# A change to a kernel

A Trainium2 kernel in Tile for eight cores. Each change is traced through the code before it is run; then its result is given, and at the end why.

## The inputs

From the reference program:

~~~python
kernel_name = 'mk_seq_preln_d1_jaxref_r8_8da034'
_drawn_inputs = setup_float32
def setup_float32(seed: int=0):
    np.random.seed(seed)
    _w = jnp.asarray
    def _L0_attn_setup():
        import jax, jax.numpy as jnp
        import numpy as np
        import math
        NUM_HEADS = 8
        EMB = 128
        HEAD_DIM = 128
        B, T = (1, 512)
        def sinusoidal_pe(T, d, dtype=jnp.float32):
            pos = jnp.arange(T, dtype=dtype)[:, None]
            inv_freq = jnp.exp(-math.log(10000.0) * jnp.arange(0, d, 2, dtype=dtype) / d)
            ang = pos * inv_freq[None, :]
            pe = jnp.zeros((T, d), dtype=dtype)
            pe = pe.at[:, 0::2].set(jnp.sin(ang))
            pe = pe.at[:, 1::2].set(jnp.cos(ang))
            return pe
        key = jax.random.key(0)
        ks = jax.random.split(key, 6)
        s = lambda fan_in: 1.0 / math.sqrt(fan_in)
        x = jax.random.normal(ks[0], (B, T, EMB), dtype=jnp.float32)
        Wq = jax.random.normal(ks[1], (EMB, NUM_HEADS * HEAD_DIM), dtype=jnp.float32) * s(EMB)
        bq = jax.random.normal(ks[2], (NUM_HEADS * HEAD_DIM,), dtype=jnp.float32) * s(EMB)
        Wkv = jax.random.normal(ks[3], (EMB, 2 * HEAD_DIM), dtype=jnp.float32) * s(EMB)
        bkv = jax.random.normal(ks[4], (2 * HEAD_DIM,), dtype=jnp.float32) * s(EMB)
        Wo = jax.random.normal(ks[5], (NUM_HEADS * HEAD_DIM, EMB), dtype=jnp.float32) * s(NUM_HEADS * HEAD_DIM)
        return {'x': x, 'Wq': Wq, 'bq': bq, 'Wkv': Wkv, 'bkv': bkv, 'Wo': Wo}
    _L0_attn_in = _L0_attn_setup()
    def _L0_ffn_setup():
        import jax, jax.numpy as jnp
        import numpy as np
        NUM_EXPERTS_TOTAL = 9
        TOP_K = 2
        key = jax.random.key(0)
        k0, k1, k2, k3, k4 = jax.random.split(key, 5)
        B, S, H, I = (2, 256, 128, 352)
        E = NUM_EXPERTS_TOTAL
        x = jax.random.normal(k0, (B, S, H), dtype=jnp.float32)
        Wr = jax.random.normal(k1, (H, E), dtype=jnp.float32) * 0.02
        Wg = jax.random.normal(k2, (E, H, I), dtype=jnp.float32) * 0.02
        Wu = jax.random.normal(k3, (E, H, I), dtype=jnp.float32) * 0.02
        Wd = jax.random.normal(k4, (E, I, H), dtype=jnp.float32) * 0.02
        return {'x': x, 'Wr': Wr, 'Wg': Wg, 'Wu': Wu, 'Wd': Wd}
    _L0_ffn_in = _L0_ffn_setup()
    _d = {'L0_attn_x': _L0_attn_in['x'], 'L0_attn_Wq': _L0_attn_in['Wq'], 'L0_attn_bq': _L0_attn_in['bq'], 'L0_attn_Wkv': _L0_attn_in['Wkv'], 'L0_attn_bkv': _L0_attn_in['bkv'], 'L0_attn_Wo': _L0_attn_in['Wo'], 'L0_ffn_Wr': _L0_ffn_in['Wr'], 'L0_ffn_Wg': _L0_ffn_in['Wg'], 'L0_ffn_Wu': _L0_ffn_in['Wu'], 'L0_ffn_Wd': _L0_ffn_in['Wd']}
    _x0 = _d['L0_attn_x']
    _d['L0_attn_x'] = jax.random.normal(jax.random.fold_in(jax.random.key(0), 1), (8, 512, 128), dtype=_x0.dtype)
    del _x0
    return _d
def setup_float32(seed=0):
    import zlib
    import numpy as np
    out = dict(_drawn_inputs(seed))
    spreads = {}
    factors = {'L0_attn_bq': 2.984,
     'L0_ffn_Wr': 8.0,
     'L0_ffn_Wg': 8.0,
     'L0_ffn_Wu': 8.0,
     'L0_ffn_Wd': 8.0}
    for name, (base, spread) in spreads.items():
        noise = np.random.default_rng([zlib.crc32(name.encode()), seed]).standard_normal(out[name].shape)
        drawn = base * np.exp(spread * noise) if base else spread * noise
        out[name] = jnp.asarray(drawn.astype(out[name].dtype))
    for name, factor in factors.items():
        out[name] = (out[name] * factor).astype(out[name].dtype)
    return out
def setup_inputs():
    return {k: jnp.asarray(v).astype(jnp.bfloat16) for k, v in setup_float32(0).items()}
~~~

## The kernel

This version passes the check below.

~~~python
import math
from contextlib import ExitStack
import numpy as np
import concourse.bass as bass
from concourse import mybir
F32 = mybir.dt.float32
BF = mybir.dt.bfloat16
FH = mybir.dt.float16
ACT = mybir.ActivationFunctionType
ALU = mybir.AluOpType
AX = mybir.AxisListType
T, E, H, NE, I = 512, 128, 8, 9, 352
NT = T // 128
SCALE = 1.0 / math.sqrt(128)
SHIFT = 6.0
ORDER = [3, 2, 1, 0]
LAG = 4
NWARM = 14
def input_shard_spec():
    return {"L0_attn_x": (("core_a", "core_b", "hbm"), None, None)}
def _pe_table():
    pos = np.arange(T, dtype=np.float64)[:, None]
    f = np.exp(-math.log(10000.0) * np.arange(0, E, 2, dtype=np.float64) / E)
    pe = np.zeros((T, E), np.float64)
    pe[:, 0::2] = np.sin(pos * f)
    pe[:, 1::2] = np.cos(pos * f)
    return np.ascontiguousarray(pe.T).astype(np.float16)
class Flow:
    def __init__(self):
        self.t = 0.0
        self.due = []
    def flush(self, upto):
        while self.due and self.due[0][0] <= upto:
            _, stages = self.due.pop(0)
            self.run(stages)
    def run(self, stages):
        cost, fn = stages[0][1:3]
        fn()
        self.t += cost
        if len(stages) > 1:
            self.side(stages[1:])
    def side(self, stages):
        self.due.append((self.t + stages[0][0], stages))
        self.due.sort(key=lambda d: d[0])
    def main(self, cost, fn):
        self.flush(self.t)
        fn()
        self.t += cost
def kernel(tc, ins, outs):
    nc = tc.nc
    x, out = ins["L0_attn_x"], outs[0]
    Wq, bq, Wkv, bkv, Wo = (ins["L0_attn_" + n] for n in ("Wq", "bq", "Wkv", "bkv", "Wo"))
    Wr, Wg, Wu, Wd = (ins["L0_ffn_" + n] for n in ("Wr", "Wg", "Wu", "Wd"))
    ident_d = nc.inline_tensor(np.eye(128, dtype=np.float16), "ident")
    pe_d = nc.inline_tensor(_pe_table(), "pet")
    sel = np.zeros((128, NE, 128), np.float16)
    for e in range(NE):
        sel[e, e, :] = 1
    sel_d = nc.inline_tensor(sel, "sel")
    with ExitStack() as st:
        cp = st.enter_context(tc.sbuf_pool(name="const", bufs=1))
        sp = st.enter_context(tc.sbuf_pool(name="small", bufs=4))
        wp = st.enter_context(tc.sbuf_pool(name="work", bufs=4))
        nc.scalar.preload_act_table_set("exp_and_others")
        xt = cp.tile([128, NT, E], BF, name="xt")
        xr = x[0].rearrange("(t p) e -> p t e", p=128)
        nc.sync.dma_start(out=xt[:, 0:2], in_=xr[:, 0:2])
        nc.scalar.dma_start(out=xt[:, 2:4], in_=xr[:, 2:4])
        ident = cp.tile([128, 128], FH, name="identt")
        nc.sync.dma_start(out=ident[:], in_=ident_d[:, :])
        wkv = cp.tile([128, 256], BF, name="wkv")
        nc.scalar.dma_start(out=wkv[:], in_=Wkv[:, :])
        wq = cp.tile([128, 1024], BF, name="wq")
        nc.sync.dma_start(out=wq[:], in_=Wq[:, :])
        brow = cp.tile([10, 128], BF, name="brow")
        nc.scalar.dma_start(out=brow[0:8, :], in_=bq.rearrange("(h d) -> h d", d=128))
        nc.sync.dma_start(out=brow[8:10, :], in_=bkv.rearrange("(h d) -> h d", d=128))
        pet = cp.tile([128, T], FH, name="pett")
        nc.scalar.dma_start(out=pet[:], in_=pe_d[:, :])
        wo = cp.tile([128, H, E], BF, name="wo")
        nc.sync.dma_start(out=wo[:], in_=Wo.rearrange("(h d) e -> d h e", d=128))
        wr = cp.tile([128, NE], BF, name="wr")
        nc.sync.dma_start(out=wr[:], in_=Wr[:, :])
        selt = cp.tile([128, NE, 128], FH, name="selt")
        nc.sync.dma_start(out=selt[:], in_=sel_d[:, :, :])
        wg = cp.tile([128, NE, 384], BF, name="wg")
        wu = cp.tile([128, NE, 384], BF, name="wu")
        wd = cp.tile([128, NE, 3, E], BF, name="wd")
        for e0 in range(0, NE, 3):
            nc.sync.dma_start(out=wg[:, e0:e0 + 3, 0:I], in_=Wg[e0:e0 + 3].rearrange("e h i -> h e i"))
            nc.sync.dma_start(out=wu[:, e0:e0 + 3, 0:I], in_=Wu[e0:e0 + 3].rearrange("e h i -> h e i"))
        nc.sync.dma_start(out=wd[:, :, 0, :], in_=Wd[:, 0:128, :].rearrange("e i h -> i e h"))
        nc.sync.dma_start(out=wd[:, :, 1, :], in_=Wd[:, 128:256, :].rearrange("e i h -> i e h"))
        nc.sync.dma_start(out=wd[0:96, :, 2, :], in_=Wd[:, 256:352, :].rearrange("e i h -> i e h"))
        warm = cp.tile([128, 512], BF, name="warm")
        nc.vector.memset(warm[:], 0.0)
        mhalf = cp.tile([128, 4], F32, name="mhalf")
        nc.gpsimd.memset(mhalf[:], -0.5)
        vwo = cp.tile([128, NT, H, 129], FH, name="vwo")
        nc.gpsimd.memset(vwo[:, :, :, 128:129], 1.0)
        nc.gpsimd.memset(wg[:, :, I:384], 0.0)
        nc.gpsimd.memset(wu[:, :, I:384], 0.0)
        nc.gpsimd.memset(wd[96:128, :, 2, :], 0.0)
        cwT = cp.tile([128, T], FH, name="cwT")
        nc.gpsimd.memset(cwT[:], 0.0)
        def rstd(var, n):
            ve = sp.tile([128, n], F32, name="bve%d" % n)
            nc.vector.tensor_scalar(ve[:], var, 1e-5, None, op0=ALU.add)
            rs = sp.tile([128, n], F32, name="brs%d" % n)
            nc.gpsimd.tensor_tensor(rs[:], ve[:], mhalf[:, 0:n], op=ALU.pow)
            return rs
        xn = cp.tile([128, NT, E], FH, name="xn")
        xnT = cp.tile([128, T], FH, name="xnT")
        kT = cp.tile([128, T], FH, name="kT")
        vT = cp.tile([128, T], FH, name="vT")
        qT = cp.tile([128, H, T], FH, name="qT")
        bT = cp.tile([128, 10], F32, name="bT")
        identb = cp.tile([128, 128], BF, name="identb")
        x1p = cp.tile([128, NT, E], F32, name="x1p")
        x2 = cp.tile([128, NT, E], FH, name="x2")
        x2T = cp.tile([128, T], FH, name="x2T")
        lrec = cp.tile([128, NT, H], F32, name="lrec")
        cw = cp.tile([128, NT, NE], FH, name="cw")
        of = cp.tile([128, NT, E], BF, name="of")
        every = cp.tile([128, NT, 8, E], BF, name="every")
        pp = st.enter_context(tc.psum_pool(name="ps", bufs=1))
        TAGS = {"mm": 3, "po0": 1, "po1": 1, "po2": 1, "ch": 2}
        def bank(tag, name, dt=F32):
            return pp.tile([128, 512 if dt == F32 else 1024], dt, name=name, tag=tag, bufs=TAGS[tag])
        fl = Flow()
        eng = mybir.EngineType
        ms = tc.manual_schedule(engines={eng.PE, eng.Activation})
        st.enter_context(ms)
        pwm = bank("mm", "pwm")
        for _ in range(NWARM):
            nc.tensor.matmul(pwm[:], warm[:, 0:128], warm[:], start=True, stop=True)
        mvs = []
        for t in range(NT):
            stt = sp.tile([128, 6], F32, name="bst")
            nc.vector.bn_stats(stt[:], xt[:, t, :])
            if t % 2 == 0:
                mv = sp.tile([128, 2, 2], F32, name="bmv")
                mvs.append(mv)
            nc.vector.bn_aggr(mv[:, t % 2, :], stt[:])
        for g in range(2):
            rs = rstd(mvs[g][:, :, 1], 2)
            for t in (2 * g, 2 * g + 1):
                nc.vector.tensor_scalar(xn[:, t, :], xt[:, t, :], mvs[g][:, t % 2, 0:1], rs[:, t % 2:t % 2 + 1],
                                        op0=ALU.subtract, op1=ALU.mult)
            pt = bank("ch", "pt", FH)
            for t in (2 * g, 2 * g + 1):
                nc.tensor.transpose(pt[:, (t % 2) * 128:(t % 2) * 128 + 128], xn[:, t, :], ident[:])
            (nc.vector.tensor_copy if g else nc.scalar.copy)(xnT[:, g * 256:(g + 1) * 256], pt[:, 0:256])
        nc.vector.tensor_copy(identb[:], ident[:])
        pb = bank("po2", "pb", BF)
        nc.tensor.transpose(pb[:, 0:10], brow[:], identb[0:10, 0:10])
        nc.vector.tensor_copy(bT[:], pb[:, 0:10])
        def kproj(tag):
            pk = bank(tag, "pk")
            nc.tensor.matmul(pk[:], wkv[:, 0:128], xnT[:], start=True, stop=True)
            nc.vector.scalar_tensor_tensor(kT[:], pk[:], bT[:, 8:9], pet[:], op0=ALU.add, op1=ALU.add)
        def vproj(tag):
            pv = bank(tag, "pv")
            nc.tensor.matmul(pv[:], wkv[:, 128:256], xnT[:], start=True, stop=True)
            nc.scalar.activation(vT[:], pv[:], ACT.Identity, bias=bT[:, 9:10])
        def qproj(h, tag):
            pq = bank(tag, "pq")
            if h % 2 == 1:
                nc.tensor.matmul(pq[:], wq[:, h * 128:(h + 1) * 128], xnT[:], start=True, stop=True)
                nc.vector.scalar_tensor_tensor(qT[:, h, :], pq[:], bT[:, h:h + 1], pet[:], op0=ALU.add, op1=ALU.add)
            else:
                nc.tensor.matmul(pq[:], ident[:], pet[:], start=True, stop=False)
                nc.tensor.matmul(pq[:], wq[:, h * 128:(h + 1) * 128], xnT[:], start=False, stop=True)
                nc.scalar.activation(qT[:, h, :], pq[:], ACT.Identity, bias=bT[:, h:h + 1])
        def vwoproj(t, hh, tag, on_act):
            pw = bank(tag, "pw")
            nc.tensor.matmul(pw[:], vT[:, t * 128:(t + 1) * 128],
                             wo[:, hh * 4:hh * 4 + 4, :].rearrange("p h e -> p (h e)"), start=True, stop=True)
            (nc.scalar.copy if on_act else nc.vector.tensor_copy)(
                vwo[:, t, hh * 4:hh * 4 + 4, 0:128], pw[:].rearrange("p (h e) -> p h e", e=128))
        pTs, pos = {}, {}
        def score(i, hh, kt):
            ps = bank("mm", "ps")
            pT = wp.tile([128, 4, 128], FH, name="pT", bufs=9)
            pTs[i, hh, kt] = pT
            nc.tensor.matmul(ps[:], kT[:, kt * 128:(kt + 1) * 128],
                             qT[:, hh * 4:hh * 4 + 4, i * 128:(i + 1) * 128], start=True, stop=True)
            nc.scalar.activation(pT[:].rearrange("p h q -> p (h q)"), ps[:], ACT.Exp, bias=-SHIFT, scale=SCALE)
            if kt == i:
                nc.gpsimd.affine_select(pT[:], pT[:], pattern=[[0, 4], [1, 128]], compare_op=ALU.is_ge,
                                        fill=0.0, base=0, channel_multiplier=-1)
        def pv(i, hh, kt, first, last):
            if i not in pos:
                pos[i] = [bank("po%d" % b, "po%d" % b) for b in range(3)]
            po, pT = pos[i], pTs.pop((i, hh, kt))
            for h in range(hh * 4, hh * 4 + 4):
                c = (h % 3) * 129
                nc.tensor.matmul(po[h // 3][:, c:c + 129], pT[:, h - hh * 4, :], vwo[:, kt, h, :],
                                 start=(first and h % 3 == 0), stop=last, skip_group_check=True)
        oscs = {}
        def norm(i, b, n):
            if i not in oscs:
                oscs[i] = wp.tile([128, H, E], FH, name="osc", bufs=2)
            v = pos[i][b][:, 0:387].rearrange("p (h c) -> p h c", c=129)[:, 0:n, :]
            nc.vector.reciprocal(lrec[:, i, b * 3:b * 3 + n], v[:, :, 128])
            nc.vector.tensor_tensor(oscs[i][:, b * 3:b * 3 + n, :], v[:, :, 0:128],
                                    lrec[:, i, b * 3:b * 3 + n].unsqueeze(2).to_broadcast([128, n, 128]), op=ALU.mult)
        def chain(i):
            S = {}
            def headsum():
                px = S["px"] = bank("ch", "px")
                nc.tensor.matmul(px[:, 0:128], identb[:], xt[:, i, :], start=True, stop=False)
                for h in range(H):
                    nc.tensor.matmul(px[:, 0:128], ident[:], oscs[i][:, h, :], start=False, stop=(h == H - 1))
                stt = sp.tile([128, 6], F32, name="bst")
                nc.vector.bn_stats(stt[:], px[:, 0:128])
                mv = sp.tile([128, 2], F32, name="bmv2")
                nc.vector.bn_aggr(mv[:], stt[:])
                rs = rstd(mv[:, 1:2], 1)
                nc.vector.tensor_scalar(x2[:, i, :], px[:, 0:128], mv[:, 0:1], rs[:], op0=ALU.subtract, op1=ALU.mult)
            def tr():
                nc.scalar.copy(x1p[:, i, :], S["px"][:, 0:128])
                pt = S["pt"] = bank("ch", "pt2", FH)
                nc.tensor.transpose(pt[:, 0:128], x2[:, i, :], ident[:])
                nc.vector.tensor_copy(x2T[:, i * 128:(i + 1) * 128], pt[:, 0:128])
            def logits():
                pl = bank("ch", "pl")
                nc.tensor.matmul(pl[:, 0:NE], x2T[:, i * 128:(i + 1) * 128], wr[:], start=True, stop=True)
                lg = S["lg"] = sp.tile([128, NE], F32, name="lg")
                nc.vector.tensor_copy(lg[:], pl[:, 0:NE])
                mx = S["mx"] = sp.tile([128, 8], F32, name="mx")
                nc.vector.max(mx[:], lg[:])
                d = S["d"] = sp.tile([128, 1], F32, name="d")
                nc.vector.tensor_scalar(d[:], mx[:, 0:1], mx[:, 1:2], None, op0=ALU.subtract)
            def top2():
                lg, mx = S["lg"], S["mx"]
                th = sp.tile([128, 1], F32, name="th")
                nc.scalar.activation(th[:], S["d"][:], ACT.Tanh, scale=0.5)
                w2 = sp.tile([128, 1], F32, name="w2")
                nc.vector.tensor_scalar(w2[:], th[:], -0.5, 0.5, op0=ALU.mult, op1=ALU.add)
                a = sp.tile([128, NE], F32, name="a")
                nc.vector.tensor_scalar(a[:], lg[:], mx[:, 0:1], th[:], op0=ALU.is_ge, op1=ALU.mult)
                b = sp.tile([128, NE], F32, name="b")
                nc.vector.tensor_scalar(b[:], lg[:], mx[:, 1:2], w2[:], op0=ALU.is_ge, op1=ALU.mult)
                nc.vector.tensor_add(cw[:, i, :], a[:], b[:])
            def cwt():
                pc = bank("ch", "pc", FH)
                nc.tensor.transpose(pc[0:NE, 0:128], cw[:, i, :], ident[:])
                nc.vector.tensor_copy(cwT[0:NE, i * 128:(i + 1) * 128], pc[0:NE, 0:128])
            fl.side([(1.5, 0.6, headsum), (2.2, 0.07, tr), (0.7, 0.04, logits), (0.8, 0, top2), (1.2, 0.07, cwt, i)])
        units = []
        for i in ORDER:
            for hh in range(2):
                s = [(i, hh, kt) for kt in range(i, -1, -1)]
                units.append((s, s if i == 0 else [s[1], s[0]] + s[2:]))
        S = [u for s, _ in units[0:4] + units[6:8] + units[4:6] for u in s]
        P = []
        for _, p in units:
            for n, u in enumerate(p):
                P.append((u, n == 0, n == len(p) - 1))
        def emit_pv():
            (i, hh, kt), first, last = P.pop(0)
            fl.main(0.53, lambda: pv(i, hh, kt, first, last))
            if last:
                if hh == 0:
                    norm(i, 0, 3)
                else:
                    norm(i, 1, 3)
                    norm(i, 2, 2)
                    chain(i)
        def emit_s():
            if S:
                u = S.pop(0)
                fl.main(0.263, lambda: score(*u))
        kproj("mm")
        qproj(0, "po0")
        qproj(1, "mm")
        qproj(2, "po1")
        qproj(3, "po2")
        vproj("ch")
        emit_s()
        vwoproj(3, 0, "po0", False)
        vwoproj(2, 0, "ch", True)
        emit_s()
        qproj(4, "po1")
        qproj(5, "po2")
        vwoproj(1, 0, "ch", False)
        emit_s()
        qproj(6, "po0")
        qproj(7, "ch")
        vwoproj(0, 0, "po1", False)
        emit_s()
        vwoproj(3, 1, "po2", False)
        vwoproj(2, 1, "ch", True)
        emit_pv()
        vwoproj(1, 1, "ch", False)
        emit_s()
        emit_pv()
        vwoproj(0, 1, "ch", True)
        while P:
            emit_s()
            emit_pv()
        nc.scalar.preload_act_table_set("silu_and_others")
        xss, hds, pouts = {}, {}, {}
        gb = [0]
        def bcast(i, e0):
            if e0 == 0:
                xss[i] = wp.tile([128, NE, 128], FH, name="xs", bufs=2)
            pbc = bank("mm", "pbc")
            for e in range(e0, e0 + 3):
                nc.tensor.matmul(pbc[:, (e - e0) * 128:(e - e0 + 1) * 128], selt[:, e, :], cwT[:, i * 128:(i + 1) * 128],
                                 start=(e == e0), stop=True, skip_group_check=True)
            nc.vector.tensor_tensor(xss[i][:, e0:e0 + 3, :], pbc[:, 0:384].rearrange("p (e t) -> p e t", t=128),
                                    x2T[:, i * 128:(i + 1) * 128].unsqueeze(1).to_broadcast([128, 3, 128]), op=ALU.mult)
        def gateup(i, e):
            pg = bank("po%d" % (gb[0] % 2), "pg")
            gb[0] += 1
            pu = bank("mm", "pu")
            for c in range(3):
                nc.tensor.matmul(pg[:, c * 128:(c + 1) * 128], wg[:, e, c * 128:(c + 1) * 128], x2T[:, i * 128:(i + 1) * 128],
                                 start=(c == 0), stop=True, skip_group_check=True)
            for c in range(3):
                nc.tensor.matmul(pu[:, c * 128:(c + 1) * 128], wu[:, e, c * 128:(c + 1) * 128], xss[i][:, e, :],
                                 start=(c == 0), stop=True, skip_group_check=True)
            sg = wp.tile([128, 384], BF, name="sg", bufs=6)
            nc.scalar.activation(sg[:], pg[:, 0:384], ACT.Silu)
            hd = hds[i, e] = wp.tile([128, 384], BF, name="hd", bufs=7)
            if e % 4 == 1:
                uc = wp.tile([128, 384], BF, name="uc")
                nc.scalar.copy(uc[:], pu[:, 0:384])
                nc.gpsimd.tensor_tensor(hd[:], sg[:], uc[:], op=ALU.mult)
            else:
                nc.vector.tensor_mul(hd[:], sg[:], pu[:, 0:384])
        def down(i, e):
            if not pouts:
                pouts[0] = bank("po2", "pout")
            hd = hds.pop((i, e))
            po = pouts[0][:, i * 128:(i + 1) * 128]
            for c in range(3):
                nc.tensor.matmul(po, hd[:, c * 128:(c + 1) * 128], wd[:, e, c, :],
                                 start=(e == 0 and c == 0), stop=(e == NE - 1 and c == 2), skip_group_check=True)
            if e == NE - 1:
                k = ORDER.index(i)
                nc.vector.tensor_add(of[:, i, :], po, x1p[:, i, :])
                cc.remote_dma_broadcast_einops(every[:, i], of[:, i, :], remote_sem=cc.sems[k], repeat="R p f -> S p R f")
        with tc.collective(replica_groups=[list(range(8))], shared_outs=[every[:]], sems=NT) as cc:
            steps = [(i, e) for i in ORDER for e in range(NE)]
            for e0 in (0, 3, 6):
                fl.main(0.2, lambda: bcast(ORDER[0], e0))
            for n in range(len(steps) + LAG):
                if n < len(steps):
                    i, e = steps[n]
                    k = ORDER.index(i)
                    fl.main(0.4, lambda: gateup(i, e))
                    if k + 1 < NT and e >= 5 and e < 8:
                        if e == 5:
                            while any(True for d in fl.due if d[1][-1][3] == ORDER[k + 1]):
                                fl.flush(fl.due[0][0])
                        fl.main(0.2, lambda: bcast(ORDER[k + 1], (e - 5) * 3))
                if n >= LAG:
                    fl.main(0.2, lambda: down(*steps[n - LAG]))
            for k, i in enumerate(ORDER):
                cc.wait_inc(cc.sems[k], 16, acquire=[every[:, i]])
                nc.sync.dma_start(out=out[:, i * 128:(i + 1) * 128, :].rearrange("r p e -> p r e"), in_=every[:, i])
~~~

## The check

Each version is built for the chip and then run in the instruction-level simulator with its race detector on. The run must end, and the outputs must be finite and agree with the reference within bounds. A version can fail by a data race, a semaphore race, a deadlock, NaN or inf, wrong values, a read of memory that it has not written, or a refusal by the build. The simulator fills memory that was never written with NaN and refuses most reads of bytes that still belong to an earlier tile. Tile gives a tile its slot at its first write; tiles of one tag take their slots in the order in which the code first writes them, while other ready work may be reordered; a deadlock over slots is found when the kernel is built.

## Change 1, to the kernel above

~~~diff
--- before.py
+++ after.py
@@ -28,22 +28,19 @@
 class Flow:
     def __init__(self):
         self.t = 0.0
+        self.n = 0
         self.due = []
-    def flush(self, upto):
-        while self.due and self.due[0][0] <= upto:
-            _, stages = self.due.pop(0)
-            self.run(stages)
-    def run(self, stages):
-        cost, fn = stages[0][1:3]
+    def at(self, delay, fn, cost=0.0):
+        self.n += 1
+        self.due.append((self.t + delay, self.n, fn, cost))
+        self.due.sort(key=lambda d: d[:2])
+    def step(self):
+        when, _, fn, cost = self.due.pop(0)
         fn()
         self.t += cost
-        if len(stages) > 1:
-            self.side(stages[1:])
-    def side(self, stages):
-        self.due.append((self.t + stages[0][0], stages))
-        self.due.sort(key=lambda d: d[0])
     def main(self, cost, fn):
-        self.flush(self.t)
+        while self.due and self.due[0][0] <= self.t:
+            self.step()
         fn()
         self.t += cost
 def kernel(tc, ins, outs):
@@ -81,6 +78,8 @@
         nc.sync.dma_start(out=wo[:], in_=Wo.rearrange("(h d) e -> d h e", d=128))
         wr = cp.tile([128, NE], BF, name="wr")
         nc.sync.dma_start(out=wr[:], in_=Wr[:, :])
+        wrh = cp.tile([128, NE], BF, name="wrh")
+        nc.gpsimd.tensor_scalar(wrh[:], wr[:], 0.5, None, op0=ALU.mult)
         selt = cp.tile([128, NE, 128], FH, name="selt")
         nc.sync.dma_start(out=selt[:], in_=sel_d[:, :, :])
         wg = cp.tile([128, NE, 384], BF, name="wg")
@@ -129,7 +128,7 @@
             return pp.tile([128, 512 if dt == F32 else 1024], dt, name=name, tag=tag, bufs=TAGS[tag])
         fl = Flow()
         eng = mybir.EngineType
-        ms = tc.manual_schedule(engines={eng.PE, eng.Activation})
+        ms = tc.manual_schedule(engines={eng.PE, eng.Activation, eng.DVE})
         st.enter_context(ms)
         pwm = bank("mm", "pwm")
         for _ in range(NWARM):
@@ -198,56 +197,73 @@
                 nc.tensor.matmul(po[h // 3][:, c:c + 129], pT[:, h - hh * 4, :], vwo[:, kt, h, :],
                                  start=(first and h % 3 == 0), stop=last, skip_group_check=True)
         oscs = {}
-        def norm(i, b, n):
+        def norm(i, b, n, on_act=False):
             if i not in oscs:
                 oscs[i] = wp.tile([128, H, E], FH, name="osc", bufs=2)
             v = pos[i][b][:, 0:387].rearrange("p (h c) -> p h c", c=129)[:, 0:n, :]
             nc.vector.reciprocal(lrec[:, i, b * 3:b * 3 + n], v[:, :, 128])
-            nc.vector.tensor_tensor(oscs[i][:, b * 3:b * 3 + n, :], v[:, :, 0:128],
-                                    lrec[:, i, b * 3:b * 3 + n].unsqueeze(2).to_broadcast([128, n, 128]), op=ALU.mult)
+            if on_act:
+                for h in range(n):
+                    nc.scalar.activation(oscs[i][:, b * 3 + h, :], v[:, h, 0:128], ACT.Copy,
+                                         scale=lrec[:, i, b * 3 + h:b * 3 + h + 1])
+            else:
+                nc.vector.tensor_tensor(oscs[i][:, b * 3:b * 3 + n, :], v[:, :, 0:128],
+                                        lrec[:, i, b * 3:b * 3 + n].unsqueeze(2).to_broadcast([128, n, 128]), op=ALU.mult)
+        chained = set()
         def chain(i):
+            q = slice(i * 128, (i + 1) * 128)
             S = {}
             def headsum():
                 px = S["px"] = bank("ch", "px")
                 nc.tensor.matmul(px[:, 0:128], identb[:], xt[:, i, :], start=True, stop=False)
                 for h in range(H):
                     nc.tensor.matmul(px[:, 0:128], ident[:], oscs[i][:, h, :], start=False, stop=(h == H - 1))
+                fl.at(0.7, stats)
+            def stats():
                 stt = sp.tile([128, 6], F32, name="bst")
-                nc.vector.bn_stats(stt[:], px[:, 0:128])
-                mv = sp.tile([128, 2], F32, name="bmv2")
+                nc.vector.bn_stats(stt[:], S["px"][:, 0:128])
+                mv = S["mv"] = sp.tile([128, 2], F32, name="bmv2")
                 nc.vector.bn_aggr(mv[:], stt[:])
-                rs = rstd(mv[:, 1:2], 1)
-                nc.vector.tensor_scalar(x2[:, i, :], px[:, 0:128], mv[:, 0:1], rs[:], op0=ALU.subtract, op1=ALU.mult)
+                S["rs"] = rstd(mv[:, 1:2], 1)
+                fl.at(1.3, normx)
+            def normx():
+                nc.vector.tensor_scalar(x2[:, i, :], S["px"][:, 0:128], S["mv"][:, 0:1], S["rs"][:],
+                                        op0=ALU.subtract, op1=ALU.mult)
+                fl.at(0.4, tr, 0.07)
             def tr():
                 nc.scalar.copy(x1p[:, i, :], S["px"][:, 0:128])
                 pt = S["pt"] = bank("ch", "pt2", FH)
                 nc.tensor.transpose(pt[:, 0:128], x2[:, i, :], ident[:])
-                nc.vector.tensor_copy(x2T[:, i * 128:(i + 1) * 128], pt[:, 0:128])
+                fl.at(0.2, trc)
+            def trc():
+                nc.vector.tensor_copy(x2T[:, q], S["pt"][:, 0:128])
+                fl.at(0.3, logits, 0.02)
             def logits():
-                pl = bank("ch", "pl")
-                nc.tensor.matmul(pl[:, 0:NE], x2T[:, i * 128:(i + 1) * 128], wr[:], start=True, stop=True)
-                lg = S["lg"] = sp.tile([128, NE], F32, name="lg")
-                nc.vector.tensor_copy(lg[:], pl[:, 0:NE])
+                pl = S["pl"] = bank("ch", "pl")
+                nc.tensor.matmul(pl[:, 0:NE], x2T[:, q], wrh[:], start=True, stop=True)
+                fl.at(0.2, top2)
+            def top2():
+                pl = S["pl"][:, 0:NE]
                 mx = S["mx"] = sp.tile([128, 8], F32, name="mx")
-                nc.vector.max(mx[:], lg[:])
-                d = S["d"] = sp.tile([128, 1], F32, name="d")
-                nc.vector.tensor_scalar(d[:], mx[:, 0:1], mx[:, 1:2], None, op0=ALU.subtract)
-            def top2():
-                lg, mx = S["lg"], S["mx"]
-                th = sp.tile([128, 1], F32, name="th")
-                nc.scalar.activation(th[:], S["d"][:], ACT.Tanh, scale=0.5)
-                w2 = sp.tile([128, 1], F32, name="w2")
-                nc.vector.tensor_scalar(w2[:], th[:], -0.5, 0.5, op0=ALU.mult, op1=ALU.add)
-                a = sp.tile([128, NE], F32, name="a")
-                nc.vector.tensor_scalar(a[:], lg[:], mx[:, 0:1], th[:], op0=ALU.is_ge, op1=ALU.mult)
-                b = sp.tile([128, NE], F32, name="b")
-                nc.vector.tensor_scalar(b[:], lg[:], mx[:, 1:2], w2[:], op0=ALU.is_ge, op1=ALU.mult)
-                nc.vector.tensor_add(cw[:, i, :], a[:], b[:])
+                nc.vector.max(mx[:], pl)
+                th = S["th"] = sp.tile([128, 1], F32, name="th")
+                nc.scalar.activation(th[:], mx[:, 1:2], ACT.Tanh, scale=-1.0, bias=mx[:, 0:1])
+                m2 = S["m2"] = sp.tile([128, NE], F32, name="m2")
+                nc.vector.tensor_scalar(m2[:], pl, mx[:, 1:2], 0.5, op0=ALU.is_ge, op1=ALU.mult)
+                m1 = S["m1"] = sp.tile([128, NE], F32, name="m1")
+                nc.vector.scalar_tensor_tensor(m1[:], pl, mx[:, 0:1], m2[:], op0=ALU.is_ge, op1=ALU.subtract)
+                fl.at(0.6, weights)
+            def weights():
+                nc.vector.scalar_tensor_tensor(cw[:, i, :], S["m1"][:], S["th"][:], S["m2"][:], op0=ALU.mult, op1=ALU.add)
+                fl.at(0.3, cwt, 0.07)
             def cwt():
-                pc = bank("ch", "pc", FH)
+                pc = S["pc"] = bank("ch", "pc", FH)
                 nc.tensor.transpose(pc[0:NE, 0:128], cw[:, i, :], ident[:])
-                nc.vector.tensor_copy(cwT[0:NE, i * 128:(i + 1) * 128], pc[0:NE, 0:128])
-            fl.side([(1.5, 0.6, headsum), (2.2, 0.07, tr), (0.7, 0.04, logits), (0.8, 0, top2), (1.2, 0.07, cwt, i)])
+                fl.at(0.2, cwc)
+            def cwc():
+                nc.vector.tensor_copy(cwT[0:NE, q], S["pc"][0:NE, 0:128])
+                chained.add(i)
+            fl.at(1.5, headsum, 0.6)
         units = []
         for i in ORDER:
             for hh in range(2):
@@ -263,10 +279,9 @@
             fl.main(0.53, lambda: pv(i, hh, kt, first, last))
             if last:
                 if hh == 0:
-                    norm(i, 0, 3)
+                    fl.at(0.15, lambda: norm(i, 0, 3, i == 0))
                 else:
-                    norm(i, 1, 3)
-                    norm(i, 2, 2)
+                    fl.at(0.15, lambda: (norm(i, 1, 3), norm(i, 2, 2, i < 2)))
                     chain(i)
         def emit_s():
             if S:
@@ -310,8 +325,9 @@
             for e in range(e0, e0 + 3):
                 nc.tensor.matmul(pbc[:, (e - e0) * 128:(e - e0 + 1) * 128], selt[:, e, :], cwT[:, i * 128:(i + 1) * 128],
                                  start=(e == e0), stop=True, skip_group_check=True)
-            nc.vector.tensor_tensor(xss[i][:, e0:e0 + 3, :], pbc[:, 0:384].rearrange("p (e t) -> p e t", t=128),
-                                    x2T[:, i * 128:(i + 1) * 128].unsqueeze(1).to_broadcast([128, 3, 128]), op=ALU.mult)
+            fl.at(0.35, lambda: nc.vector.tensor_tensor(
+                xss[i][:, e0:e0 + 3, :], pbc[:, 0:384].rearrange("p (e t) -> p e t", t=128),
+                x2T[:, i * 128:(i + 1) * 128].unsqueeze(1).to_broadcast([128, 3, 128]), op=ALU.mult))
         def gateup(i, e):
             pg = bank("po%d" % (gb[0] % 2), "pg")
             gb[0] += 1
@@ -330,35 +346,40 @@
                 nc.scalar.copy(uc[:], pu[:, 0:384])
                 nc.gpsimd.tensor_tensor(hd[:], sg[:], uc[:], op=ALU.mult)
             else:
-                nc.vector.tensor_mul(hd[:], sg[:], pu[:, 0:384])
+                fl.at(0.9, lambda: nc.vector.tensor_mul(hd[:], sg[:], pu[:, 0:384]))
         def down(i, e):
-            if not pouts:
-                pouts[0] = bank("po2", "pout")
+            k = ORDER.index(i)
+            if e == 0:
+                pouts[i] = bank("ch" if k % 2 else "po2", "pout")
             hd = hds.pop((i, e))
-            po = pouts[0][:, i * 128:(i + 1) * 128]
+            po = pouts[i][:, 0:128]
             for c in range(3):
                 nc.tensor.matmul(po, hd[:, c * 128:(c + 1) * 128], wd[:, e, c, :],
                                  start=(e == 0 and c == 0), stop=(e == NE - 1 and c == 2), skip_group_check=True)
             if e == NE - 1:
-                k = ORDER.index(i)
-                nc.vector.tensor_add(of[:, i, :], po, x1p[:, i, :])
-                cc.remote_dma_broadcast_einops(every[:, i], of[:, i, :], remote_sem=cc.sems[k], repeat="R p f -> S p R f")
+                fl.at(0.3, lambda: done(i, k, po))
+        def done(i, k, po):
+            nc.vector.tensor_add(of[:, i, :], po, x1p[:, i, :])
+            cc.remote_dma_broadcast_einops(every[:, i], of[:, i, :], remote_sem=cc.sems[k], repeat="R p f -> S p R f")
         with tc.collective(replica_groups=[list(range(8))], shared_outs=[every[:]], sems=NT) as cc:
             steps = [(i, e) for i in ORDER for e in range(NE)]
+            while ORDER[0] not in chained:
+                fl.step()
             for e0 in (0, 3, 6):
-                fl.main(0.2, lambda: bcast(ORDER[0], e0))
+                fl.main(0.2, lambda e0=e0: bcast(ORDER[0], e0))
             for n in range(len(steps) + LAG):
                 if n < len(steps):
                     i, e = steps[n]
                     k = ORDER.index(i)
                     fl.main(0.4, lambda: gateup(i, e))
                     if k + 1 < NT and e >= 5 and e < 8:
-                        if e == 5:
-                            while any(True for d in fl.due if d[1][-1][3] == ORDER[k + 1]):
-                                fl.flush(fl.due[0][0])
+                        while ORDER[k + 1] not in chained:
+                            fl.step()
                         fl.main(0.2, lambda: bcast(ORDER[k + 1], (e - 5) * 3))
                 if n >= LAG:
                     fl.main(0.2, lambda: down(*steps[n - LAG]))
+            while fl.due:
+                fl.step()
             for k, i in enumerate(ORDER):
                 cc.wait_inc(cc.sems[k], 16, acquire=[every[:, i]])
                 nc.sync.dma_start(out=out[:, i * 128:(i + 1) * 128, :].rearrange("r p e -> p r e"), in_=every[:, i])
~~~

### Trace

1. The diff, hunk by hunk.
- `Flow`: a list of (due, n, fn, cost) callbacks replaces the staged lists; `main` empties what is due, `step` pops one.
- `wrh`: new [128,9] bf16 tile, Pool writes 0.5·`wr`.
- `manual_schedule` now also fixes VectorE's order.
- `norm`: an optional ScalarE branch reading `lrec` as scale; deferred by 0.15.
- `chain`: split into ten callbacks; tag `ch` (2 banks) for px, pt2, pl, pc; new small tiles m1, m2; lg, d, w2, a, b removed; `chained` set added.
- `bcast`: VectorE multiply deferred 0.35 (tag `mm`, 3 banks).
- `gateup`: VectorE multiply deferred 0.9 (`mm`, `hd` 7 slots, `sg` 6).
- `down`: one bank per i, `po2` for k = 0, 2 and `ch` for k = 1, 3; `done` deferred 0.3.
- Driver: loops on `chained`, final drain of `fl.due`.

2. Router arithmetic. Logits are halved, exactly in bf16. `th` = tanh(−mx1 + mx0) = tanh((l0−l1)/2), as before. m2 is 0.5 on both winners. m1 is 1−0.5 = 0.5 on the first, −0.5 on the second, 0 elsewhere. cw = m1·th + m2 gives 0.5+0.5th and 0.5−0.5th. The old form gave th + 0.5 − 0.5th and 0.5 − 0.5th: equal values.

3. Operand legality. `top2` has VectorE read one PSUM tensor, `pl`, with SBUF scalars; the Trainium skill (PSUM) allows one tensor input from PSUM. Pool's new operation touches SBUF only. The ScalarE branch scales by a [128,1] fp32 pointer, which the activation formula admits; for Copy in particular the skill does not spell out a pointer scale. `lrec` is written by the reciprocal just above. `wrh` is written before the logits read it.

4. Does a deferred xs write come after its reader? Starting at t0, bcasts run at t0, t0+0.2, t0+0.4, with multiplies due at 0.35, 0.55, 0.75. `gateup(3,0)` enters at t0+0.6 and reads slice 0, already emitted. Slice 6 is read six steps later. At a boundary the last bcast runs at e = 7; two downs and gateup 8 come before the next i. Closed by `while self.due and self.due[0][0] <= self.t`.

5. Does `down` read `hd` before it is written? A multiply is due 0.9 after its gateup. Step 0: gateups at 0, 0.4, 0.8, 1.2, 1.6; down(0) at 2.0. Middle: four steps of 0.6, so 2.4 or more. Last: gateup 35 at t, downs 31 to 35 at t+0.4, 0.6, 0.8, 1.0, 1.2; the multiply is emitted at 1.0, before down 35. The lambdas capture local `hd`, `sg`, `pu`.

6. `mm` rotation. Three gateups later is at least 1.2 after, above 0.9. Around e = 5 the sequence is pu5 (t), pbc (0.4), pu6 (0.8), pbc (1.2), pu7 (1.6), pbc (2.0), pu8 (2.4). The bcast at 1.2 follows pu5, read at once on ScalarE since 5%4 = 1. The one at 2.0 follows pu6, whose multiply is due at 1.7. pu8 follows the pbc of 1.2, due 1.55. Each old reader is emitted first. `hd` has at most about six live of 7, `sg` fewer.

7. Does a new PV tile get written before the deferred `norm` of the old one? PV units count 8, 14, 18, 20 by i. Scores: four precede PV 1, a fifth precedes PV 2, then PV k follows score k+3, so scores end at PV 17. Up to there `emit_s` adds 0.263 > 0.15, so norm is emitted first. After PV 18 (end of i = 1) there is no score: `emit_pv` for PV 19 may enter with the norms of i = 1 still pending. PV 19 writes head 3 into a new `po1` tile before `norm(1,1,3)` is emitted.

8. Is that a cycle? Slots go at first write, and a release depends on all accessors of the old tile, so PE waits for that norm. Norm needs only PV 18. A cycle would need VectorE work ahead of norm to depend on PE work behind PV 19. Norm is due at T18+0.15; the flush before PV 20 runs at about T18+0.53. Any PE stage popped there schedules its VectorE reader at least 0.2 after that time, hence after norm. VectorE stages popped ahead of norm read PE stages emitted before PV 19. ScalarE's `Tanh` is emitted a stage before `weights`, which is due 0.6 later. No cycle. `po0` was closed earlier by norm(1,0), emitted before PV 17.

9. `po` banks afterwards. norm(0,0) is due T19+0.15, emitted by T20; norm(0,1) and norm(0,2) by T20+0.2, while `gateup` first takes `po0` at T20+0.6 and `pout` takes `po2` later still.

10. `ch` with two chains open, from T18: px1 1.5, px0 2.56, pt1 3.9, pl1 4.4, tr0 4.96, pl0 5.46, pc1 5.5, pc0 6.56. pt1 takes px1's bank, whose last reader, the x1p copy, is emitted just ahead. At pl1, px0 is live but pt1's reader went out at 4.1, so a free bank exists. Slots come from the free pool, so pl1 need not wait on px0. A strict rotation would put pl1 behind px0's copy on ScalarE, itself behind Tanh(1); the printed allocator rule does not do that. At pc1, only pl0 is live.

11. `pout` on `ch`: down(2,0) is at step 13, about 8 after T20, when chain 0 (5.7 long) is finished; one bank held is harmless. For k = 3, `while ORDER[k + 1] not in chained` has run. `start=(e == 0 and c == 0)` opens each new bank.

12. `osc` has 2 slots: norm(0,0) needs headsum(2), emitted at about T14+1.5, well before T19. headsum comes at 1.5, after norm's 0.15. Bank sharing between ScalarE and VectorE on px or po0 is serialised per bank by the framework.

13. The tail: `while fl.due: fl.step()` emits the last `done` before `wait_inc`; four broadcasts still map to sems 0 to 3.

14. Weighing: no early read, wrong value or cycle was found. The riskiest new access is PV 19's write into `po1` ahead of the emission of norm(1,1); it is closed by the release depending on all accessors and by `fl.at(0.15, ...)` preceding any new PE-dependent VectorE stage. Remaining doubts are the Copy with a pointer scale and the allocation on `ch`. The forecast is a pass.

Verdict before the run: it passes the check (chance of passing: 77 in 100).

### Result

The version deadlocked.

~~~text
concourse.bass_interp.DeadlockException: Deadlock detected!
Tile pc_645 (needed by I-646, InstMatmult from kernel.py::261) is waiting for a slot of tag 'ch' of pool 'ps' (bufs=2); all of that tag's slots are held by px_565, px_610.
If the tiles on a line above must be live at the same time, raise bufs= for their tag or give some of them another tag.
Core 0, ins I-649, InstMatmult from kernel.py::336 deadlocked waiting for instruction I-646, InstMatmult from kernel.py::261 to start in instruction I-649
Core 0, ins I-650, InstMatmult from kernel.py::336 deadlocked waiting for instruction I-649, InstMatmult from kernel.py::336 to start in instruction I-650
Core 0, ins I-651, InstMatmult from kernel.py::336 deadlocked waiting for instruction I-649, InstMatmult from kernel.py::336 to start in instruction I-651
Core 0, ins I-652, InstMatmult from kernel.py::339 deadlocked waiting for instruction I-651, InstMatmult from kernel.py::336 to start in instruction I-652
Core 0, ins I-653, InstMatmult from kernel.py::339 deadlocked waiting for instruction I-652, InstMatmult from kernel.py::339 to start in instruction I-653
Core 0, ins I-654, InstMatmult from kernel.py::339 deadlocked waiting for instruction I-652, InstMatmult from kernel.py::339 to start in instruction I-654
Core 0, ins I-656, InstActivation from kernel.py::342 deadlocked waiting for instruction I-650, InstMatmult from kernel.py::336 to complete in instruction I-656
Core 0, ins I-656, InstActivation from kernel.py::342 deadlocked waiting for instruction I-649, InstMatmult from kernels/t
~~~

## Trying a fix

pc_645 finds both `ch` banks held by px_565 and px_610. Recounting `Flow` from PV 14 gives likely owners: chain 2's `pc`, chain 1's and chain 0's `px`. Step 10 leaves chain 2 out. The headsums run near 5.0 and 6.3; `cwt` of chain 2 is flushed near 7.3, before `tr` of chain 1, due 7.66 or later. PE stops at I-646. Chain 1's x1p copy, which would free its bank, comes in ScalarE's order behind Silu I-656, which waits for I-650 behind I-646. The message is cut there. The change's split into `fl.at` stages let three chains overlap. All eight banks are assigned, and `pout` also uses `ch`, so one chain may hold only one bank. Queueing each headsum behind the previous `cwc` supplies that at every stage.

~~~diff
--- before.py
+++ after.py
@@ -211,4 +211,5 @@
                                         lrec[:, i, b * 3:b * 3 + n].unsqueeze(2).to_broadcast([128, n, 128]), op=ALU.mult)
         chained = set()
+        waiting = []
         def chain(i):
             q = slice(i * 128, (i + 1) * 128)
@@ -264,5 +265,12 @@
                 nc.vector.tensor_copy(cwT[0:NE, q], S["pc"][0:NE, 0:128])
                 chained.add(i)
-            fl.at(1.5, headsum, 0.6)
+                waiting.pop(0)
+                if waiting:
+                    fl.at(0.0, waiting[0], 0.6)
+            def ready():
+                waiting.append(headsum)
+                if len(waiting) == 1:
+                    fl.at(0.0, headsum, 0.6)
+            fl.at(1.5, ready)
         units = []
         for i in ORDER:
~~~

Within one chain each `ch` tile's last reader is emitted before the next tile, so chain and `pout` together need at most two banks. The queue keeps `ORDER`, and every forced step has a stage to pop. The new risk is `osc`, with two slots: headsum(2) now follows `cwc` of chain 3, before PV 17, still ahead of norm(0,0). The later chains finish before their broadcasts by the count. A second hidden fault remains possible, but a pass is likely. Chance of passing: 88 in 100.

The patched version passed the check.

The pass confirms that serialising the chains clears the wait for a `ch` slot; the queue was tested as a whole, and the patched version was not run on a chip. "let three chains overlap" misnames the trigger: the starting kernel overlaps them too, and the change moved `cwt` of chain 2 ahead of `tr` of chain 1. The patch cures the fault with more order than needed, giving up all overlap between chains.

## Why change 1 failed

The deciding rule is code order on the `manual_schedule` engines together with the two slots of tag `ch`: a request that finds the tag full is met only if some holder's last reader can run without anything that comes behind the request. A last reader that is already emitted is the simple case, provided that what it waits for is ahead of the request too. The starting kernel also has three chains open. Its `fl.side` delays put `tr` of chain 1, with the copy that frees `px`, ahead of `cwt` of chain 2, so a bank could come free. No line enforced that order; only the delays did.

On a chip. The build stops while the instructions are being ordered, so no program exists and nothing reaches a chip.

The trace in hindsight. Step 10 counted "two chains open, from T18" without checking that chain 2 was over. Its headsum is emitted about 1.9 before T18, and seven more stages precede its `cwt`, each run only when `main` or `step` takes it from the due list. "At pc1, only pl0 is live" therefore examined the wrong `pc`.

Step 8's "No cycle" holds for PV 19 and `po1` alone; step 14 stretched it to the whole kernel. The patched version leaves those lines as they were and passes.

To carry over. When a change splits a chain into timed stages that each take a slot of one small tag on engines held in code order, run the clock for every chain still open, and check at each request that finds the tag full that some holder's last reader is emitted before it or, as with `norm(1, 1, 3)` after PV 19, behind it, and in either case that neither this reader nor anything ahead of it in its engine's order waits for work at or behind the request.
